# A change to a kernel

A Trainium2 kernel in raw Bass. Each change is traced through the code before it is run; then its result is given, and at the end why.

## The inputs

The reference program's inputs, by name, type and shape:

~~~text
L0_attn_x: float32 [8, 1024, 128]
L0_attn_ln_w: float32 [128]
L0_attn_ln_b: float32 [128]
L0_attn_in_proj_w: float32 [128, 800]
L0_attn_conv_w: float32 [512, 4]
L0_attn_conv_b: float32 [512]
L0_attn_dt_bias: float32 [32]
L0_attn_A_log: float32 [32]
L0_attn_D_skip: float32 [32]
L0_attn_rms_w: float32 [256]
L0_attn_out_proj_w: float32 [256, 128]
L0_attn_mlp_w1: float32 [128, 512]
L0_attn_mlp_b1: float32 [512]
L0_attn_mlp_w2: float32 [512, 128]
L0_attn_mlp_b2: float32 [128]
L0_ffn_Wr: float32 [128, 8]
L0_ffn_br: float32 [8]
L0_ffn_W1: float32 [8, 128, 512]
L0_ffn_b1: float32 [8, 512]
L0_ffn_W2: float32 [8, 512, 128]
L0_ffn_b2: float32 [8, 128]
~~~

## The kernel

This version passes the check below. Parts that the changes do not touch are left out, as marked.

~~~python
from contextlib import ExitStack
import concourse.bass as bass
from concourse import mybir
F32 = mybir.dt.float32
BF16 = mybir.dt.bfloat16
I32 = mybir.dt.int32
U32 = mybir.dt.uint32
ALU = mybir.AluOpType
ACT = mybir.ActivationFunctionType
AX = mybir.AxisListType
P = 128
SEQS, LEN, D = 8, 1024, 128
STEPS = LEN // P
TILES = SEQS * STEPS
TOKENS = SEQS * LEN
# ... lines 16 to 24 left out
EXPERTS = 8
CAP = -(-12 * TOKENS // (10 * EXPERTS))
# ... lines 27 to 34 left out
FAR = 65536.0
def need(eng, sem, t, back=0):
    value = t + 1 - back
    if not isinstance(value, int) or value > 0:
        eng.wait_ge(sem, value)
carrier = [None]
def need_apart(eng, sem, t, back=0):
    need(eng, sem, t, back)
# ... lines 43 to 60 left out
def build(nc, x, ln_w, ln_b, in_proj_w, conv_w, conv_b, dt_bias, A_log, D_skip, rms_w, out_proj_w,
# ... lines 62 to 65 left out
    with ExitStack() as ctx:
# ... lines 67 to 71 left out
        def sem(name):
            s = nc.alloc_semaphore(name=name)
            stage_sems.append(s)
            return s
# ... lines 76 to 121 left out
        with ExitStack() as st:
            st.callback(stage_over)
            def sbt(name, shape, dt=F32):
                return st.enter_context(nc.sbuf_tensor(name, shape, dt))
# ... lines 126 to 148 left out
            pC = [pE[0][:, :], pE[1][:, :], pT[0][:, 0, :], pT[0][:, 1, :]]
            pG = [[pT[1][:, 0, :], pT[1][:, 1, :], pR[:, :], pX[:, :]], pC]
            s_x = [sem(f"n_x{g}") for g in range(STEPS)]
            (loaded, s_first, s_zrow, s_mask, s_ident, s_ones, s_masks, s_eps, s_stat, s_agg, s_root, s_sc, s_sh, s_hna, s_hc, s_hnp,
             s_turn, s_aff, s_halo, s_raw, s_raws, s_back, s_rawr, s_min, s_exp, s_ln, s_a, s_neg, s_dt, s_da, s_pc, s_post, s_pre,
             s_pg, s_gap, s_fin, s_all, s_fold) = (
                 sem("n_" + n) for n in (
# ... lines 156 to 167 left out
            def _(sp):
# ... lines 169 to 184 left out
                for dst, src in loads:
                    sp.dma_start(dst, src).then_inc(loaded, 16)
# ... lines 187 to 196 left out
            def _(g_):
# ... lines 198 to 208 left out
                def keep(ap, base, step, chan, cmp=ALU.is_ge, fill=0.0):
                    nonlocal n
                    g_.affine_select(out=ap, in_=ap, compare_op=cmp, fill=fill, base=base,
                                     pattern=[[step, ap.shape[-1]]], channel_multiplier=chan).then_inc(s_mask, 1)
# ... lines 213 to 225 left out
                def apply(g):
# ... lines 227 to 230 left out
                    g_.tensor_tensor(hc[:, :, :], xall[:, t, :], mv[:, t, 0:1].broadcast_to(wide), ALU.subtract).then_inc(s_hc, 1)
# ... lines 232 to 250 left out
            def _(pe):
# ... lines 252 to 275 left out
                def sums(q):
# ... lines 277 to 279 left out
                    pe.matmul(pC[q], centre[:, :], flat(da, q), start=True, stop=True).then_inc(s_pc, 1)
                def gaps(h):
# ... lines 282 to 290 left out
                    rows_of(3, c1 - QC // 2, c2 - QC // 2, 3, 0, True).then_inc(s_pg, 1)
                    pe.wait_ge(s_pg, 2 * h + 1)
# ... lines 293 to 299 left out
                    i.then_inc(s_pg, 1)
# ... lines 301 to 323 left out
            def _(a):
                first = [(lnw[:, :], ln_w.rearrange("(p a) -> p a", a=1)),
# ... lines 326 to 330 left out
                for dst, src in first:
                    a.dma_start(dst, src).then_inc(s_first, 16)
                a.wait_ge(s_eps, 2)
                a.activation(warm[:, :], eps[:, :], ACT.Sqrt, bias=eps2[:, 0:1])
                def root(g):
                    need(a, s_agg, g)
                    a.activation(sd2[:, group(g)], mv[:, group(g), 1], ACT.Sqrt, bias=eps2[:, 0:1], scale=1.0 + EPS).then_inc(s_root, 1)
# ... lines 338 to 351 left out
                def kept(q):
                    need(a, s_raw, q)
                    need(a, s_back, q, 2)
                    a.activation(raws[:, q % 2, :], pR[:, :], ACT.Copy).then_inc(s_raws, 1)
                def exp(q):
                    need(a, s_min, q)
                    a.activation(flat(work, q), flat(work, q), ACT.Exp).then_inc(s_exp, 1)
                def ln(q):
                    need(a, s_exp, q)
                    a.activation(flat(work, q), flat(work, q), ACT.Ln, bias=1.0).then_inc(s_ln, 1)
                def powers(q):
                    need(a, s_pc, q)
                    a.activation(flat(pre, q), pC[q], ACT.Exp, scale=-1.0).then_inc(s_pre, 1)
                    a.activation(flat(post, q), pC[q], ACT.Exp).then_inc(s_post, 1)
# ... lines 366 to 378 left out
                a.activation(sd1[:, :], mv[:, :, 1], ACT.Sqrt, bias=eps[:, 0:1]).then_inc(s_root, 1)
# ... lines 380 to 390 left out
                for h in range(2):
                    a.wait_ge(s_pg, 2 * h + 2)
# ... lines 393 to 395 left out
            def _(v):
# ... lines 397 to 414 left out
                def biased(q):
                    need(v, s_back, q)
                    v.tensor_tensor(dt[:, QT * q:QT * (q + 1), :], pX[:, :].rearrange("p (b h) -> p b h", h=HEADS),
                                    dtb[:, :].unsqueeze(1).broadcast_to([P, QT, HEADS]), ALU.add).then_inc(s_rawr, 1)
# ... lines 419 to 422 left out
                def decay(q):
                    need(v, s_ln, q)
                    v.scalar_tensor_tensor(out=flat(dt, q), in0=flat(dt, q), scalar=0.0, in1=flat(work, q),
                                           op0=ALU.max, op1=ALU.add).then_inc(s_dt, 1)
                    need(v, s_dt, q)
                    v.tensor_tensor(da[:, QT * q:QT * (q + 1), :], dt[:, QT * q:QT * (q + 1), :],
                                    aneg[:, :].unsqueeze(1).broadcast_to([P, QT, HEADS]), ALU.mult).then_inc(s_da, 1)
# ... lines 430 to 465 left out
        with ExitStack() as st:
            st.callback(stage_over)
            G2 = 2
            PAIRS = TILES // G2
# ... lines 470 to 472 left out
            def sbt(name, shape, dt=F32):
                return st.enter_context(nc.sbuf_tensor(name, shape, dt))
# ... lines 475 to 501 left out
            (s_z0, s_ptx, s_ptb, s_xt, s_bt, s_bs, s_cs, s_pg, s_gm, s_xa, s_dx, s_ps, s_sa, s_ua, s_sb, s_st, s_py, s_y1,
             s_y2, s_pz, s_zs, s_yg, s_sq, s_pyt, s_yt, s_po, s_o) = (sem("s_" + n) for n in (
                 "zero", "ptx", "ptb", "xt", "bt", "bs", "cs", "pg", "gm", "xa", "dx", "ps", "sa", "ua", "sb", "st", "py", "y1",
                 "y2", "pz", "zs", "yg", "sq", "pyt", "yt", "po", "o"))
            s_u, s_tap0, s_tap1, s_tap2, s_tap3 = ([sem(f"s_{n}{m}") for m in range(4)] for n in ("u", "ta", "tb", "tc", "td"))
            s_tap = [s_tap0, s_tap1, s_tap2, s_tap3]
            s_far, s_ext, s_inv, s_all, s_row = (sem("s_" + n) for n in ("far", "ext", "inv", "all", "row"))
# ... lines 509 to 529 left out
            def _(g):
# ... lines 531 to 535 left out
                def scale(p):
# ... lines 537 to 539 left out
                def skip(p):
                    need(g, s_y2, p, 4)
                    g.tensor_tensor(dx[:, p % 4, :].rearrange("p (t h c) -> p t h c", t=G2, c=HD),
                                    xt[:, p % 2, :].rearrange("p (t h c) -> p t h c", t=G2, c=HD),
                                    dskip[:, :].unsqueeze(1).unsqueeze(3).broadcast_to([P, G2, HEADS, HD]), ALU.mult).then_inc(s_dx, 1)
                def gated(p):
# ... lines 546 to 548 left out
                    g.tensor_tensor(y2[:, :], y1[:, p % 2, :], dx[:, p % 4, :], ALU.add).then_inc(s_y2, 1)
# ... lines 550 to 557 left out
            def _(pe):
# ... lines 559 to 581 left out
                def gram(p):
# ... lines 583 to 588 left out
                    i.then_inc(s_pg, 1)
# ... lines 590 to 639 left out
            def _(a):
                def first_tap(m):
                    def stage(p):
# ... lines 643 to 650 left out
                        a.activation(by_tile(cv[:, p % 2, m, :]), columns(m)[:, :, 0:P], ACT.Identity,
                                     bias=tap_b[:, m:m + 1], scale=tap_w[:, m, 0:1]).then_inc(s_tap[0][m], 1)
# ... lines 653 to 674 left out
                def turned(p):
                    need(a, s_pyt, p)
                    need(a, s_po, p, 2)
                    a.activation(yt[:, p % 2, :], pO[:, 0:WI], ACT.Copy).then_inc(s_yt, 1)
                def squares(p):
                    for t in range(G2):
                        need(a, s_sq, G2 * p + t, G2)
                        a.activation(sq[:, t, :], yg[:, p % 2, INNER * t:INNER * (t + 1)], ACT.Square,
                                     accum_out=ssq[:, G2 * p + t:G2 * p + t + 1]).then_inc(s_sq, 1)
                def projected(p):
# ... lines 685 to 687 left out
                    a.activation(proj[:, G2 * p:G2 * (p + 1), :].rearrange("p t d -> p (t d)"), pO[:, 0:W], ACT.Copy).then_inc(s_o, 1)
# ... lines 689 to 691 left out
            def _(v):
                def taps(m0):
                    def stage(p):
                        for tap in range(1, TAPS):
                            for m in (m0, m0 + 1):
                                need(v, s_tap[tap - 1][m], p)
                                v.scalar_tensor_tensor(out=by_tile(cv[:, p % 2, m, :]), in0=columns(m)[:, :, tap:tap + P],
                                                       scalar=tap_w[:, m, tap:tap + 1], in1=by_tile(cv[:, p % 2, m, :]),
                                                       op0=ALU.mult, op1=ALU.add).then_inc(s_tap[tap][m], 1)
# ... lines 701 to 706 left out
                def add_a(p):
                    need(v, s_ps, p)
                    need(v, s_sa, p)
                    v.tensor_tensor(pS[0][:, 0:WI], sa[:, p % 3, :], pS[0][:, 0:WI], ALU.add).then_inc(s_ua, 1)
# ... lines 711 to 714 left out
                def add_b(p):
                    need(v, s_sb, p)
                    v.tensor_tensor(mine(p), sB[:, p % 2, :], pS[1][:, 0:WI], ALU.add).then_inc(s_st, 1)
# ... lines 718 to 743 left out
                v.tensor_scalar(steep[0:1, :], farthest[0:1, :], STEEP, None, ALU.is_gt).then_inc(s_all, 1)
        is_steep = nc.values_load(steep[0:1, 0:1], min_val=0, max_val=1,
                                  skip_runtime_bounds_check_because="a comparison wrote it")
        with nc.If(is_steep > 0):
            with ExitStack() as st:
                st.callback(stage_over)
                def sbt(name, shape, dt=F32):
                    return st.enter_context(nc.sbuf_tensor(name, shape, dt))
# ... lines 752 to 766 left out
                (s_masks, s_const, s_done, s_u, s_tap, s_xs, s_b, s_c, s_z, s_pz, s_ptr, s_xt, s_bt, s_da, s_sums, s_exp, s_pg,
                 s_g, s_xd, s_xr, s_dx, s_ud, s_pd, s_ed, s_w, s_py, s_pi, s_ps, s_dec, s_ya, s_yb, s_yc, s_yg, s_pyt, s_yt,
                 s_po) = (sem("g_" + n) for n in (
# ... lines 770 to 772 left out
                s_dts = sem("g_dts")
# ... lines 774 to 797 left out
                def _(pe):
                    pe.wait_ge(s_masks, 4)
                    with pe.Fori(0, TILES) as t:
# ... lines 801 to 821 left out
                        pe.matmul(pG[:, 0:P], bs[:, :], cs[:, :], start=True, stop=True).then_inc(s_pg, 1)
# ... lines 823 to 830 left out
                        pe.matmul(pS[:, 0:INNER], cs[:, :], at_tile(state, t & (SEQS - 1)), start=True, stop=True).then_inc(s_pi, 1)
# ... lines 832 to 843 left out
                def _(a):
                    with a.Fori(0, TILES) as t:
                        need(a, s_u, t)
                        for m in range(4):
                            i = a.activation(cv[:, m, :], pU[m // 2][:, XBLK * (m % 2):XBLK * (m % 2) + P], ACT.Identity,
                                             bias=tap_b[:, m:m + 1], scale=tap_w[:, m, 0:1])
# ... lines 850 to 856 left out
                        a.activation(cs[:, :], cv[:, 3, :], ACT.Silu).then_inc(s_c, 1)
# ... lines 858 to 861 left out
                        i.then_inc(s_exp, 1)
# ... lines 863 to 866 left out
                        a.activation(yt[:, :], pO[:, 0:2 * P], ACT.Copy).then_inc(s_yt, 1)
                        a.activation(sq[:, :], yg[:, :], ACT.Square, accum_out=ssq[:, bass.ds(t, 1)]).then_inc(s_done, 1)
                        need(a, s_po, t)
                        a.activation(at_tile(proj, t), pO[:, 2 * P:3 * P], ACT.Copy).then_inc(s_done, 1)
                @block.vector
                def _(v):
# ... lines 873 to 877 left out
                    with v.Fori(0, TILES) as t:
                        need(v, s_u, t)
                        v.tensor_copy(xs[:, :], xT[:, bass.ds(t, 1), HALO:XBLK].rearrange("p a c -> p (a c)")).then_inc(s_xs, 1)
                        v.tensor_copy(da_t[:, :], at_tile(das, t)).then_inc(s_da, 1)
                        for tap in range(1, TAPS):
                            v.wait_ge(s_tap, 4 * t + tap)
                            for m in range(4):
                                c0 = XBLK * (m % 2) + tap
                                i = v.scalar_tensor_tensor(out=cv[:, m, :], in0=pU[m // 2][:, c0:c0 + P], scalar=tap_w[:, m, tap:tap + 1],
                                                           in1=cv[:, m, :], op0=ALU.mult, op1=ALU.add)
# ... lines 888 to 891 left out
                        need(v, s_exp, t)
                        need(v, s_xd, t)
                        v.tensor_tensor(heads(xr[:, :]), heads(xd[:, :]), over_channels(e_after[:, :]), ALU.mult).then_inc(s_xr, 1)
                        need(v, s_pg, t)
                        v.tensor_tensor(gram_[:, :], pG[:, 0:P], upto[:, :], ALU.mult).then_inc(s_g, 1)
                        need_apart(v, s_g, t)
                        with v.Fori(0, HEADS) as h:
                            v.tensor_scalar(ud[:, :], upto[:, :], da_t[:, bass.ds(h, 1)], None, ALU.mult).then_inc(s_ud, 1)
                            v.wait_ge(s_ed, HEADS * t + h + 1)
                            v.tensor_tensor(wt[:, :], ed[:, :], gram_[:, :], ALU.mult).then_inc(s_w, 1)
                        need(v, s_pi, t)
                        v.tensor_tensor(heads(y0[:, :]), heads(pS[:, 0:INNER]), over_channels(e_upto[:, :]), ALU.mult).then_inc(s_ya, 1)
                        need(v, s_ya, t)
                        v.tensor_tensor(y1[:, :], y0[:, :], pY[:, 0:INNER], ALU.add).then_inc(s_yb, 1)
                        need(v, s_yb, t)
                        v.tensor_tensor(y2[:, :], y1[:, :], dx[:, :], ALU.add).then_inc(s_yc, 1)
# ... lines 908 to 914 left out
                        v.tensor_tensor(mine, decayed[:, :], pS[:, INNER:2 * INNER], ALU.add).then_inc(s_done, 1)
        with ExitStack() as st:
# ... lines 917 to 919 left out
            def sbt(name, shape, dt=F32):
                return st.enter_context(nc.sbuf_tensor(name, shape, dt))
# ... lines 922 to 941 left out
            s_x = [sem(f"m_x{k}") for k in range(2)]
            (s_r, s_res, s_h0, s_h0b, s_pT, s_hT, s_ph, s_h1a, s_h1b, s_pm, s_at, s_un, s_x1, s_xl, s_keep, s_px, s_xlT, s_pl,
             s_lg, s_hn, s_extra) = (sem("m_" + n) for n in (
                 "r", "res", "h0", "h0b", "pT", "hT", "ph", "h1a", "h1b", "pm", "at", "un", "xone", "xl", "keep", "px",
                 "xlT", "pl", "lg", "hn", "extra"))
            s_ph2 = sem("m_ph2")
            s_extra2 = sem("m_extra2")
            s_st = [sem(f"m_st{i}") for i in range(3)]
            s_var = [sem(f"m_var{i}") for i in range(3)]
            s_sd = [sem(f"m_sd{i}") for i in range(3)]
            s_rs = [sem(f"m_rs{i}") for i in range(3)]
# ... lines 953 to 957 left out
            def _(sp):
                for k in range(2):
                    sp.dma_start(rows[:, bass.ds(SEQS * k, SEQS), 0:D], x_v[k]).then_inc(s_x[k], 16)
                with sp.Fori(1, STEPS // 2) as j:
                    for k in range(2):
                        sp.wait_ge(s_x[k], 16 * j)
                        sp.dma_start(rows[:, bass.ds(2 * SEQS * j + SEQS * k, SEQS), 0:D],
                                     x_v[bass.ds(2 * j + k, 1)].rearrange("a p b d -> p (a b) d")).then_inc(s_x[k], 16)
            def tiles(ap, g):
                return ap[:, bass.ds(G * g, G), :]
            @block.gpsimd
            def _(g_):
                def residual_bias(g, m):
                    need_apart(g_, s_h0, g)
                    need_apart(g_, s_at, g, 8)
                    g_.tensor_tensor(h0b[:, m], h0[:, m % NB], b2row[:, :].unsqueeze(1).broadcast_to([P, G, D]), ALU.add).then_inc(s_h0b, 1)
                def add_x(g, m):
                    need_apart(g_, s_un, g)
                    g_.tensor_tensor(tiles(x1, g), rows[:, bass.ds(G * g, G), 0:D], un[:, m % NB], ALU.add).then_inc(s_x1, 1)
                def keep(g, m):
                    need_apart(g_, s_xl, g)
                    g_.tensor_copy(rows[:, bass.ds(G * g, G), 0:D], xl[:, m % NB]).then_inc(s_keep, 1)
# ... lines 980 to 984 left out
            def _(a):
                def root(n):
                    def stage(g, m):
# ... lines 988 to 990 left out
                        a.activation(sd[:, n, k], mv[:, n, k, :, 1], ACT.Sqrt, bias=eps[:, 0:1]).then_inc(s_sd[n], 1)
                    return stage
                def centre_x(g, m):
                    a.wait_ge(s_x[m // 4], 16 * (g // 8 + 1) if isinstance(g, int) else 16 * ((g - m) >> 3) + 16)
                    need(a, s_h0, g, NB)
                    for i in range(G):
                        t = bass.ds(G * g + i, 1)
                        ins = a.activation(res[:, m % NB, i, :], rows[:, t, 0:D].rearrange("p a d -> p (a d)"), ACT.Identity, bias=minus_m[:, t], scale=rstd[:, t])
                    ins.then_inc(s_res, 1)
                def turned(g, m):
                    need(a, s_pT, g)
                    need(a, s_ph, g, NB)
                    a.activation(hT[:, m % NB, :], pT[:, 0:N], ACT.Identity, bias=lnb[:, 0:1], scale=lnw[:, 0:1]).then_inc(s_hT, 1)
                def relus(g, m):
                    need(a, s_pm, g, NB)
                    for half_, (ready, done) in enumerate(((s_ph, s_h1a), (s_ph2, s_h1b))):
                        need(a, ready, g)
                        for c in range(2 * half_, 2 * half_ + 2):
                            ins = a.activation(h1[:, m % NB, c, :], pH[half_][:, N * (c % 2):N * (c % 2 + 1)], ACT.Relu,
                                               bias=b1_col[:, c:c + 1])
                        ins.then_inc(done, 1)
                def turned_xl(g, m):
                    need(a, s_px, g)
                    need(a, s_pl, g, NB)
                    a.activation(xlT[:, m % NB, :], pX[:, 0:N], ACT.Copy).then_inc(s_xlT, 1)
                a.activation(sd_y[:, :], ssq[:, :], ACT.Sqrt, bias=eps[:, 0:1], scale=1.0 / INNER).then_inc(s_extra2, 1)
# ... lines 1017 to 1019 left out
            def _(v):
                def x1_of(g):
                    return lambda i: x1[:, bass.ds(G * g + i, 1), :].rearrange("p a d -> p (a d)")
# ... lines 1023 to 1037 left out
                def normed(n, dst, src, k, done):
                    for i in range(G):
                        ins = v.tensor_scalar(dst[:, k, i, :], src(i), mv[:, n, k, i, 0:1], rs[:, n, k, i:i + 1],
                                              ALU.subtract, ALU.mult)
# ... lines 1042 to 1048 left out
                def residual(g, m):
# ... lines 1050 to 1053 left out
                    for i in range(G):
                        t = bass.ds(G * g + i, 1)
                        ins = v.scalar_tensor_tensor(out=h0[:, k, i, :], in0=proj[:, t, :].rearrange("p a d -> p (a d)"),
                                                     scalar=root_y[:, t], in1=res[:, k, i, :], op0=ALU.mult, op1=ALU.add)
# ... lines 1058 to 1062 left out
                def mlp_out(g, m):
# ... lines 1064 to 1066 left out
                    v.tensor_tensor(at[:, m % NB].rearrange("p a d -> p (a d)"), pM[m % 2][:, 0:N], h0b[:, m].rearrange("p a d -> p (a d)"), ALU.add).then_inc(s_at, 1)
# ... lines 1068 to 1076 left out
                def logit(g, m):
                    need(v, s_pl, g)
                    v.tensor_tensor(tiles(logits, g), pL[:, 0:G * EXPERTS].rearrange("p (a e) -> p a e", e=EXPERTS),
                                    brow[:, :].unsqueeze(1).broadcast_to([P, G, EXPERTS]), ALU.add).then_inc(s_lg, 1)
# ... lines 1081 to 1092 left out
            def _(pe):
# ... lines 1094 to 1099 left out
                def up(g, m):
                    need(pe, s_hT, g)
                    for half_, (done, free) in enumerate(((s_ph, s_h1a), (s_ph2, s_h1b))):
                        need(pe, free, g, 1)
                        for c in range(2):
                            f = 2 * half_ + c
                            ins = pe.matmul(pH[half_][:, N * c:N * (c + 1)], w_m1[:, P * f:P * (f + 1)], hT[:, m % NB, :], start=True, stop=True)
# ... lines 1107 to 1125 left out
                    for i in range(G):
                        ins = pe.matmul(pL[:, EXPERTS * i:EXPERTS * (i + 1)], xlT[:, m % NB, P * i:P * (i + 1)], w_r[:, :], start=True, stop=True)
                    ins.then_inc(s_pl, 1)
                skewed8(pe, [(5, down), (3, up), (12, route), (2, turn), (11, turn_xl)])
        with ExitStack() as st:
            st.callback(stage_over)
            def sbt(name, shape, dt=F32):
                return st.enter_context(nc.sbuf_tensor(name, shape, dt))
            def pst(name, shape=[P, 512]):
                return st.enter_context(nc.psum_tensor(name, shape, F32))
            E = EXPERTS
            pr, eq, w, gt_, f1, f2, gates, selq = (sbt("r_" + n, [P, TILES, E]) for n in (
                "pr", "eq", "w", "gt", "f1", "f2", "gates", "selq"))
            rev = sbt("r_rev", [P, E])
            mx, sm, m1, m2, wm = (sbt("r_" + n, [P, TILES]) for n in ("mx", "sm", "m1", "m2", "wm"))
            slot, part_i = (sbt("r_" + n, [P, TILES], I32) for n in ("slot", "part"))
            col_of, lane_of, high = (sbt("r_" + n, [P, 2 * TILES, 2], BF16) for n in ("col", "lane", "high"))
            cols, lanes = sbt("r_cols", [P, COLS], BF16), sbt("r_lanes", [P, P], BF16)
            own = sbt("r_own", [P, 1])
            SET = 4
            SETS = 2 * TILES // SET
            hot = sbt("r_hot", [P, 4, SET, P], BF16)
            here = sbt("r_here", [P, 4, SET, COLS], BF16)
            digits = sbt("r_digits", [P, 4, SET, 2, COLS], BF16)
            acc, vals, vacant = sbt("r_acc", [P, 2, COLS]), sbt("r_vals", [P, COLS]), sbt("r_vacant", [P, COLS])
            pL = pst("r_pL")
            s_hot, s_mm, s_rows = sem("r_hot"), sem("r_mm"), sem("r_rows")
            s_here, s_high, s_low, s_bits = (sem("r_" + n) for n in ("here", "high", "low", "bits"))
# ... lines 1154 to 1173 stand in the diff
                    stage(0, k)
                with eng.Fori(1, SETS // 4 - 1) as j:
                    for k in range(4):
                        stage(j, k)
                for k in range(4):
                    stage(SETS // 4 - 1, k)
            def twice(ap, i, width):
                return ap[:, bass.ds(SET * i, SET), :].unsqueeze(2).broadcast_to([P, SET, width // 2, 2])
            def counted(ap, width):
                return ap[:, :].rearrange("p (c two) -> p c two", two=2).unsqueeze(1).broadcast_to([P, SET, width // 2, 2])
            def paired(ap):
                return ap.rearrange("p s (c two) -> p s c two", two=2)
            def over_e(ap):
                return ap.unsqueeze(2).broadcast_to([P, TILES, E])
            def by_chunk(ap, q):
                return ap.rearrange("p (h q b) e -> p q e b h", h=2, q=4)[:, q]
            @block.gpsimd
            def _(g):
                g.memset(full[:, :], 1.0).then_inc(s_c, 1)
                g.memset(same_e[:, :], 1.0).then_inc(s_c, 1)
                g.iota(rev[:, :], [[-1, E]], base=E, channel_multiplier=0, allow_small_or_imprecise_dtypes=True).then_inc(s_c, 1)
                for c in range(2):
                    g.iota(high[:, TILES * c:TILES * (c + 1), :], [[1, STEPS], [STEPS, SEQS], [0, 2]], base=1 + TILES * c, channel_multiplier=0,
                           allow_small_or_imprecise_dtypes=True)
                g.iota(cols[:, :], [[1, COLS]], base=0, channel_multiplier=0, allow_small_or_imprecise_dtypes=True)
                g.iota(lanes[:, :], [[1, P]], base=0, channel_multiplier=0, allow_small_or_imprecise_dtypes=True)
                g.iota(own[:, :], [[0, 1]], base=0, channel_multiplier=1, allow_small_or_imprecise_dtypes=True).then_inc(s_c, 1)
                g.memset(base[:, :], -1.0).then_inc(s_c, 1)
                g.wait_ge(s_c, 5)
                n = 5
                se = same_e[:, :].rearrange("p (e c) -> p e c", c=16)
                for b_, s_, m_ in ((0, -16, 1), (15, 16, -1)):
                    g.affine_select(out=se, in_=se, compare_op=ALU.is_ge, fill=0.0, base=b_, pattern=[[s_, E], [0, 16]],
                                    channel_multiplier=m_).then_inc(s_c, 1)
                    n += 1
                    g.wait_ge(s_c, n)
                g.affine_select(out=before[:, :], in_=same_e[:, :], compare_op=ALU.is_ge, fill=0.0, base=-1,
                                pattern=[[1, P]], channel_multiplier=-1).then_inc(s_c, 1)
                for e in range(1, E):
# ... lines 1213 to 1222 stand in the diff
                sp.wait_ge(s_go, 2)
                for step in range(STEPS):
                    sp.dma_start(rows_d[step], rows[:, SEQS * step:SEQS * (step + 1), :]).then_inc(s_rows, 16)
                sp.wait_ge(s_rows, 16 * STEPS)
            @block.scalar
# ... lines 1228 to 1233 stand in the diff
                    need(a, s_here, i)
                    a.activation(digits[:, k, :, 1, :], here[:, k], ACT.Identity, scale=own[:, 0:1]).then_inc(s_low, 1)
                sets(a, low_digit)
            @block.tensor
            def _(pe):
                for q in range(4):
# ... lines 1240 to 1248 stand in the diff
                pe.wait_ge(s_pos, 1)
                for q in range(4):
                    pe.transpose(pI[:, P * q:P * (q + 1)], pos[:, P * q:P * (q + 1)], ident[:, :]).then_inc(s_pi, 1)
                def place(j, k):
                    i = 4 * j + k
                    need(pe, s_hot, i)
                    need(pe, s_high, i)
                    need(pe, s_low, i)
                    for u in range(SET):
                        first, last = (isinstance(i, int) and (i, u) == x for x in ((0, 0), (SETS - 1, SET - 1)))
                        ins = pe.matmul(pL[:, 0:2 * COLS], hot[:, k, u, :], digits[:, k, u].rearrange("p d c -> p (d c)"),
                                        start=first, stop=last)
                    ins.then_inc(s_mm, 1)
                sets(pe, place)
            @block.vector
            def _(v):
                chain = [0]
                def link(ins):
                    chain[0] += 1
                    ins.then_inc(s_v, 1)
                    v.wait_ge(s_v, chain[0])
                def best(src, top, first, weight):
                    link(v.tensor_reduce(top, src, AX.X, ALU.max))
                    link(v.tensor_tensor(eq[:, :, :], src, over_e(top), ALU.is_equal))
                    link(v.tensor_tensor(w[:, :, :], eq[:, :, :], rev[:, :].unsqueeze(1).broadcast_to([P, TILES, E]), ALU.mult))
                    link(v.tensor_reduce(weight, w[:, :, :], AX.X, ALU.max))
                    link(v.tensor_tensor(first, w[:, :, :], over_e(weight), ALU.is_equal))
                v.wait_ge(s_c, 5)
                link(v.tensor_reduce(mx[:, :], logits[:, :, :], AX.X, ALU.max))
                v.tensor_tensor(eq[:, :, :], logits[:, :, :], over_e(mx[:, :]), ALU.subtract).then_inc(s_ex, 1)
                v.wait_ge(s_exp, 1)
                link(v.tensor_reduce(sm[:, :], pr[:, :, :], AX.X, ALU.add))
                link(v.reciprocal(mx[:, :], sm[:, :]))
                link(v.tensor_tensor(pr[:, :, :], pr[:, :, :], over_e(mx[:, :]), ALU.mult))
                best(pr[:, :, :], m1[:, :], f1[:, :, :], wm[:, :])
                link(v.scalar_tensor_tensor(out=gt_[:, :, :], in0=f1[:, :, :], scalar=-2.0, in1=pr[:, :, :], op0=ALU.mult, op1=ALU.add))
                best(gt_[:, :, :], m2[:, :], f2[:, :, :], wm[:, :])
                link(v.tensor_tensor(selq[:, :, :], f1[:, :, :], f2[:, :, :], ALU.add))
                link(v.tensor_tensor(gates[:, :, :], pr[:, :, :], selq[:, :, :], ALU.mult))
                link(v.scalar_tensor_tensor(out=gates[:, :, :], in0=selq[:, :, :], scalar=-1.0, in1=gates[:, :, :],
                                            op0=ALU.add, op1=ALU.add))
                for q in range(4):
# ... lines 1291 to 1328 stand in the diff
                v.tensor_copy(ends[:, 0:1], scg[:, 511:512]).then_inc(s_end, 1)
# ... lines 1330 to 1351 stand in the diff
                    link(v.tensor_copy(col_of[:, TILES * c:TILES * (c + 1), :], part_i[:, :].unsqueeze(2).broadcast_to([P, TILES, 2])))
                def mark(j, k):
                    i = 4 * j + k
                    need(v, s_low, i, 4)
                    v.tensor_tensor(paired(here[:, k]), counted(cols, COLS), twice(col_of, i, COLS), ALU.is_equal).then_inc(s_here, 1)
                    need(v, s_mm, i, 4)
                    v.tensor_tensor(paired(hot[:, k]), counted(lanes, P), twice(lane_of, i, P), ALU.is_equal).then_inc(s_hot, 1)
                    need(v, s_here, i)
                    v.tensor_tensor(paired(digits[:, k, :, 0, :]), paired(here[:, k]), twice(high, i, COLS), ALU.mult).then_inc(s_high, 1)
                sets(v, mark)
                v.wait_ge(s_mm, SETS)
                link(v.tensor_copy(acc[:, :, :].rearrange("p d c -> p (d c)"), pL[:, 0:2 * COLS]))
                link(v.scalar_tensor_tensor(out=vals[:, :], in0=acc[:, 0, :], scalar=float(P), in1=acc[:, 1, :],
                                            op0=ALU.mult, op1=ALU.add))
                link(v.tensor_scalar(vals[:, :], vals[:, :], -float(P), None, ALU.add))
                link(v.tensor_scalar(vacant[:, :], acc[:, 0, :], 0.0, FAR + P, ALU.is_equal, ALU.mult))
                link(v.tensor_scalar(is_other[:, :], vals[:, :], float(TOKENS), None, ALU.is_ge))
                link(v.tensor_scalar(is_first[:, :], is_other[:, :], -1.0, 1.0, ALU.mult, ALU.add))
                link(v.tensor_tensor(acc[:, 1, :], vals[:, :], vacant[:, :], ALU.add))
                link(v.tensor_copy(choice_of[:, :], acc[:, 1, :]))
                link(v.scalar_tensor_tensor(out=vals[:, :], in0=is_other[:, :], scalar=-float(TOKENS), in1=vals[:, :],
                                            op0=ALU.mult, op1=ALU.add))
                link(v.tensor_scalar(vals[:, :], vals[:, :], 0.0, None, ALU.max))
                link(v.tensor_copy(token_of[:, :], vals[:, :]))
        with ExitStack() as st:
            st.callback(stage_over)
            G = ROWS // P
            TOTAL = EXPERTS * ESTEPS
            RING = 2 * ESTEPS
            LAG = 6
            def sbt(name, shape, dt=F32):
                return st.enter_context(nc.sbuf_tensor(name, shape, dt))
# ... lines 1384 to 1404 left out
            s_in = [sem(f"c_in{g}") for g in range(GROUPS)]
            (s_ys2, s_st, s_var, s_sd, s_rs, s_sh, s_yna, s_ynv, s_ot, s_out) = (
                sem("c_" + n) for n in ("ys", "st", "var", "sd", "rs", "shift", "yna", "ynv", "ot", "out"))
# ... lines 1408 to 1420 left out
            s_we = [sem("e_we0"), sem("e_we1")]
            s_xg = [sem(f"e_xg{k}") for k in range(RING)]
            s_scat = [sem(f"e_scat{k}") for k in range(RING)]
            (s_g1, s_g2, s_gate, s_pt, s_xgT, s_ph0, s_ph1, s_h0, s_h1, s_po, s_ys, s_yo) = (
                sem("e_" + n) for n in ("g1", "g2", "gate", "pt", "xgT", "ph0", "ph1", "h0", "h1", "po", "ys", "yo"))
# ... lines 1426 to 1458 left out
            def _(g):
                def fetch(n):
# ... lines 1461 to 1463 left out
                    for i in range(G):
                        g.indirect_dma_start(xg[:, n % RING, i, :], None, table,
                                             bass.IndirectOffsetOnAxis(ap=token_of[:, G * n + i:G * n + i + 1], axis=0),
                                             bounds_check=TOKENS - 1, oob_is_err=False).then_inc(s_xg[n % RING], 16)
                def leave(n):
                    need(g, s_yo, n)
                    for i in range(G):
                        g.indirect_dma_start(choice, bass.IndirectOffsetOnAxis(ap=choice_of[:, G * n + i:G * n + i + 1], axis=0),
# ... lines 1472 to 1475 left out
                def add_x1(n):
                    need(g, s_yna, n)
                    need(g, s_ynv, n)
                    g.tensor_tensor(ys[:, n], ys[:, n], x1[:, CG * n:CG * (n + 1), :], ALU.add).then_inc(s_ot, 1)
                in_turn(GROUPS, [(0, add_x1)])
            @block.tensor
            def _(pe):
# ... lines 1483 to 1488 left out
                def up(n):
                    weights(pe, n)
                    need(pe, s_xgT, n)
                    for half_, (done, free) in enumerate(((s_ph0, s_h0), (s_ph1, s_h1))):
                        need(pe, free, n, 2)
                        for c in range(2):
                            f = 2 * half_ + c
                            ins = pe.matmul(pH[n % 2][half_][:, ROWS * c:ROWS * (c + 1)], we1[:, expert(n), P * f:P * (f + 1)],
# ... lines 1497 to 1509 left out
            def _(a):
                def silus(n):
                    weights(a, n)
                    need(a, s_po, n, 2)
                    for half_, (src, done) in enumerate(((s_ph0, s_h0), (s_ph1, s_h1))):
                        need(a, src, n)
                        for c in range(2):
                            f = 2 * half_ + c
                            ins = a.activation(hb[:, n % 2, f, :], pH[n % 2][half_][:, ROWS * c:ROWS * (c + 1)], ACT.Silu,
                                               bias=be1[:, expert(n), f:f + 1])
                        ins.then_inc(done, 1)
                staged([(0, silus)])
                def rooted(g):
                    need(a, s_var, g)
                    a.activation(c_sd[:, g, :], c_mv[:, g, :, 1], ACT.Sqrt, bias=eps[:, 0:1]).then_inc(s_sd, 1)
                def normal(g):
                    need(a, s_sh, g)
                    for i in range(CG - 1):
                        ins = a.activation(ys[:, g, i, :], ys[:, g, i, :], ACT.Identity, bias=c_sh[:, g, i:i + 1], scale=c_rs[:, g, i:i + 1])
# ... lines 1529 to 1531 left out
            def _(v):
                def gates_of(n):
# ... lines 1534 to 1540 left out
                    v.tensor_tensor(gate[:, k, :], g1[:, k, :], g2[:, k, :], ALU.add).then_inc(s_gate, 1)
# ... lines 1542 to 1545 left out
                def results(n):
# ... lines 1547 to 1549 left out
                    v.tensor_tensor(ysum[:, n % 2], pO[n % 2][:, 0:ROWS].rearrange("p (g d) -> p g d", g=G),
                                    be2[:, expert(n), :].unsqueeze(1).broadcast_to([P, G, D]), ALU.add).then_inc(s_ys, 1)
# ... lines 1552 to 1559 left out
                def moments(g):
                    v.wait_ge(s_in[g], 32)
                    v.tensor_tensor(ys[:, g], ys[:, g], yb[:, g], ALU.add).then_inc(s_ys2, 1)
# ... lines 1563 to 1572 left out
                def inverse(g):
# ... lines 1574 to 1580 left out
                    v.tensor_scalar(ys[:, g, i, :], ys[:, g, i, :], c_mv[:, g, i, 0:1], c_rs[:, g, i:i + 1],
                                    ALU.subtract, ALU.mult).then_inc(s_ynv, 1)
# ... lines 1583 to 1602 left out
~~~

## The check

Each version is built for the chip and then run in the instruction-level simulator with its race detector on. The run must end, and the outputs must be finite and agree with the reference within bounds. A version can fail by a data race, a semaphore race, a deadlock, NaN or inf, wrong values, a read of memory that it has not written, or a refusal by the build. The simulator fills memory that was never written with NaN and refuses most reads of bytes that still belong to an earlier tile.

## Change 1, to the kernel above

~~~diff
--- before.py
+++ after.py
@@ -1154,20 +1154,30 @@
             gq = sbt("r_gq", [P, 4, P])
             gT, above, same, scg, sce, pos, full = (sbt("r_" + n, [P, 512]) for n in (
                 "gT", "above", "same", "scg", "sce", "pos", "full"))
-            thr, pick = (sbt("r_" + n, [P, 1], I32) for n in ("thr", "pick"))
-            cand = sbt("r_cand", [P, 3], I32)
-            cnt, reach, digit = sbt("r_cnt", [P, 3]), sbt("r_reach", [P, 3]), sbt("r_digit", [P, 1])
+            hi_i, lo_i = (sbt("r_" + n, [P, 512], I32) for n in ("hi_i", "lo_i"))
+            hi, lo, fine = (sbt("r_" + n, [P, 512]) for n in ("hi", "lo", "fine"))
+            signs = sbt("r_signs", [P, 2, 512], BF16)
+            cand, later, found = (sbt("r_" + n, [P, 4]) for n in ("cand", "later", "found"))
+            cnt_v, cnt_a, half = (sbt("r_" + n, [P, 2]) for n in ("cnt_v", "cnt_a", "half"))
+            reach, digit = sbt("r_reach", [P, 4]), sbt("r_digit", [P, 1])
             ends = sbt("r_ends", [P, 2])
-            offs = sbt("r_offs", [P, 5])
+            offs = sbt("r_offs", [P, 7])
             base = sbt("r_base", [P, 1])
-            same_e = sbt("r_same_e", [P, P])
+            same_e, half_e = sbt("r_same_e", [P, P]), sbt("r_half_e", [P, P])
             before = sbt("r_before", [P, P])
             pG, pC, pI = pst("r_pG"), pst("r_pC"), pst("r_pI")
-            s_c, s_v, s_ex, s_exp, s_q, s_pg, s_cnt, s_tot, s_end, s_off, s_pos, s_pi, s_go = (
-                sem("r_" + n) for n in ("c", "v", "ex", "exp", "q", "pg", "cnt", "tot", "end", "off", "pos", "pi", "go"))
-            s_pick, s_thr, s_digit, s_cand = (sem("r_" + n) for n in ("pick", "thr", "digit", "cand"))
-            PAIRS = 15
-            options = sbt("r_options", [P, PAIRS + 1, 3], I32)
+            s_c, s_v, s_ex, s_exp, s_q, s_pg, s_tot, s_end, s_off, s_pos, s_pi, s_go = (
+                sem("r_" + n) for n in ("c", "v", "ex", "exp", "q", "pg", "tot", "end", "off", "pos", "pi", "go"))
+            s_digit, s_cand, s_later, s_found, s_cnt_v, s_cnt_a, s_hi, s_low_i, s_lo, s_fine, s_half = (
+                sem("r_" + n) for n in ("digit", "cand", "later", "found", "cnt_v", "cnt_a", "hi", "low_i", "lo", "fine", "half_"))
+            LOW = 7
+            COARSE, FINE = 10, 4
+            ROUNDS = COARSE + FINE
+            unit = [1.0] * COARSE + [2.0 ** -LOW] * FINE
+            step = [5.0 ** (COARSE - 1 - i) for i in range(COARSE)] + [5.0 ** (FINE - 1 - i) * 2.0 ** -LOW for i in range(FINE)]
+            start_of = [(step[i], 2 * step[i], unit[i] / 2 - 3 * step[i], unit[i] / 2 - 4 * step[i]) for i in range(ROUNDS)]
+            starts = sbt("r_starts", [P, ROUNDS, 4])
+            moves = sbt("r_moves", [P, ROUNDS, 4])
             block = st.enter_context(nc.Block())
             def sets(eng, stage):
                 for k in range(4):
@@ -1213,10 +1223,15 @@
                     g.affine_select(out=base[:, :], in_=base[:, :], compare_op=ALU.is_ge, fill=REGION * e - 1.0,
                                     base=16 * e - 1, pattern=[[0, 1]], channel_multiplier=-1).then_inc(s_c, 1)
                     g.wait_ge(s_c, n + 1 + e)
-                for b in range(PAIRS):
-                    for o in range(3):
-                        g.memset(options[:, b, o:o + 1], (o + 1) << (2 * (PAIRS - 1 - b)))
-                g.memset(options[:, PAIRS, :], 0).then_inc(s_bits, 1)
+                g.memset(half[:, :], 512.0)
+                g.wait_ge(s_c, n + E)
+                g.tensor_scalar(half_e[:, :], same_e[:, :], 0.5, None, ALU.mult).then_inc(s_half, 1)
+                for i in range(ROUNDS):
+                    for o in range(4):
+                        g.memset(starts[:, i, o:o + 1], start_of[i][o])
+                    g.memset(moves[:, i, 0:2], step[i])
+                    ins = g.memset(moves[:, i, 2:4], -step[i])
+                ins.then_inc(s_bits, 1)
             @block.sync
             def _(sp):
                 rows_d = table.rearrange("(b s p) c -> s p b c", s=STEPS, p=P)
@@ -1228,6 +1243,17 @@
             def _(a):
                 a.wait_ge(s_ex, 1)
                 a.activation(pr[:, :, :], eq[:, :, :], ACT.Exp).then_inc(s_exp, 1)
+                a.wait_ge(s_low_i, 1)
+                a.activation(lo[:, :], lo_i[:, :], ACT.Copy, scale=2.0 ** -LOW).then_inc(s_lo, 1)
+                def counted_above(i):
+                    need(a, s_cand, i)
+                    a.wait_ge(*((s_hi, 1) if i < COARSE else (s_fine, 1)))
+                    src = hi if i < COARSE else fine
+                    for o in range(2):
+                        ins = a.activation(signs[:, o, :], src[:, :], ACT.Sign, bias=cand[:, 2 + o:3 + o], accum_out=cnt_a[:, o:o + 1])
+                    ins.then_inc(s_cnt_a, 1)
+                for i in range(ROUNDS):
+                    counted_above(i)
                 def low_digit(j, k):
                     i = 4 * j + k
                     need(a, s_mm, i, 4)
@@ -1240,9 +1266,14 @@
                     pe.wait_ge(s_q, q + 1)
                     pe.transpose(pG[:, P * q:P * (q + 1)], gq[:, q, :], ident[:, :]).then_inc(s_pg, 1)
                 pe.wait_ge(s_c, 15)
-                with pe.Fori(0, PAIRS) as i:
-                    pe.wait_ge(s_cnt, i + 1)
-                    pe.matmul(pC[:, 0:3], same_e[:, :], cnt[:, :], start=True, stop=True).then_inc(s_tot, 1)
+                pe.wait_ge(s_half, 1)
+                for i in range(ROUNDS):
+                    need(pe, s_digit, i, 1)
+                    pe.matmul(pC[:, 2:4], half_e[:, :], half[:, :], start=True, stop=False)
+                    need(pe, s_cnt_a, i)
+                    pe.matmul(pC[:, 2:4], half_e[:, :], cnt_a[:, :], start=False, stop=True)
+                    need(pe, s_cnt_v, i)
+                    pe.matmul(pC[:, 0:2], same_e[:, :], cnt_v[:, :], start=True, stop=True).then_inc(s_tot, 1)
                 pe.wait_ge(s_end, 2)
                 pe.matmul(pC[:, 0:2], before[:, :], ends[:, :], start=True, stop=True)
                 pe.matmul(pC[:, 2:4], same_e[:, :], ends[:, :], start=True, stop=True).then_inc(s_off, 1)
@@ -1291,38 +1322,66 @@
                     v.tensor_copy(gq[:, q, :].rearrange("p (e b h) -> p e b h", e=E, h=2), by_chunk(gates[:, :, :], q)).then_inc(s_q, 1)
                 v.tensor_copy(rows[:, :, D], m1[:, :]).then_inc(s_go, 1)
                 v.tensor_copy(rows[:, :, D + 1], m2[:, :]).then_inc(s_go, 1)
-                v.memset(thr[:, :], 0)
+                v.memset(found[:, :], 0.0).then_inc(s_found, 1)
                 v.wait_ge(s_bits, 1)
-                v.tensor_copy(cand[:, :], options[:, 0, :]).then_inc(s_cand, 1)
+                v.tensor_copy(cand[:, :], starts[:, 0, :]).then_inc(s_cand, 1)
+                v.tensor_copy(later[:, :], starts[:, 1, :]).then_inc(s_later, 1)
                 v.wait_ge(s_pg, 4)
                 link(v.tensor_copy(gT[:, :], pG[:, :]))
-                def search(i):
+                v.tensor_scalar(hi_i[:, :], gT[:, :].bitcast(I32), LOW, None, ALU.arith_shift_right).then_inc(s_v, 1)
+                chain[0] += 1
+                v.tensor_scalar(lo_i[:, :], gT[:, :].bitcast(I32), (1 << LOW) - 1, None, ALU.bitwise_and).then_inc(s_low_i, 1)
+                v.wait_ge(s_v, chain[0])
+                v.tensor_copy(hi[:, :], hi_i[:, :]).then_inc(s_hi, 1)
+                def counts(i):
                     need(v, s_cand, i)
-                    for o in range(3):
-                        ins = v.tensor_scalar((above, same, pos)[o][:, :], gT[:, :], cand[:, o:o + 1].bitcast(F32), 0.0, ALU.is_ge, ALU.add,
-                                              accum_out=cnt[:, o:o + 1])
-                    ins.then_inc(s_cnt, 1)
+                    src = hi if i < COARSE else fine
+                    for o in range(2):
+                        ins = v.tensor_scalar((above, same)[o][:, :], src[:, :], cand[:, o:o + 1], 0.0, ALU.is_ge, ALU.add,
+                                              accum_out=cnt_v[:, o:o + 1])
+                    ins.then_inc(s_cnt_v, 1)
+                def proceed(i):
+                    v.scalar_tensor_tensor(out=found[:, :], in0=moves[:, i, :], scalar=digit[:, 0:1], in1=found[:, :],
+                                           op0=ALU.mult, op1=ALU.add).then_inc(s_found, 1)
+                def look_ahead(i):
+                    need(v, s_found, i + (i >= COARSE))
+                    v.tensor_tensor(later[:, :], found[:, :], starts[:, i + 1, :], ALU.add).then_inc(s_later, 1)
+                def decide(i):
                     need(v, s_tot, i)
-                    v.tensor_scalar(reach[:, :], pC[:, 0:3], float(CAP), 0.0, ALU.is_ge, ALU.add,
+                    v.tensor_scalar(reach[:, :], pC[:, 0:4], float(CAP), 0.0, ALU.is_ge, ALU.add,
                                     accum_out=digit[:, :]).then_inc(s_digit, 1)
                     need(v, s_digit, i)
-                    v.scalar_tensor_tensor(out=pick[:, :], in0=digit[:, :], scalar=1.0,
-                                           in1=options[:, bass.ds(i, 1), 0:1].rearrange("p a b -> p (a b)"),
-                                           op0=ALU.mult, op1=ALU.mult).then_inc(s_pick, 1)
-                    need(v, s_pick, i)
-                    v.tensor_tensor(thr[:, :], thr[:, :], pick[:, :], ALU.bitwise_or).then_inc(s_thr, 1)
-                    need(v, s_thr, i)
-                    v.tensor_tensor(cand[:, :], thr[:, :].broadcast_to([P, 3]),
-                                    options[:, bass.ds(i + 1, 1), :].rearrange("p a b -> p (a b)"),
-                                    ALU.bitwise_or).then_inc(s_cand, 1)
-                with v.Fori(0, PAIRS // 3) as j:
-                    for u in range(3):
-                        search(3 * j + u)
-                v.wait_ge(s_cnt, PAIRS)
-                t = thr[:, :].bitcast(F32)
-                v.tensor_scalar(above[:, :], gT[:, :], t, None, ALU.is_gt).then_inc(s_v, 1)
+                def next_cand(i):
+                    need(v, s_later, i - (i >= COARSE))
+                    v.scalar_tensor_tensor(out=cand[:, :], in0=moves[:, i, :], scalar=digit[:, 0:1], in1=later[:, :],
+                                           op0=ALU.mult, op1=ALU.add).then_inc(s_cand, 1)
+                v.wait_ge(s_hi, 1)
+                for first, last in ((0, COARSE - 1), (COARSE, ROUNDS - 1)):
+                    for i in range(first, last + 1):
+                        counts(i)
+                        if i > first:
+                            proceed(i - 1)
+                            if i < last:
+                                look_ahead(i)
+                            else:
+                                need(v, s_found, i + (i >= COARSE))
+                        decide(i)
+                        if i < last:
+                            next_cand(i)
+                    proceed(last)
+                    need(v, s_found, last + (2 if last >= COARSE else 1))
+                    if last < ROUNDS - 1:
+                        v.wait_ge(s_lo, 1)
+                        v.scalar_tensor_tensor(out=fine[:, :], in0=hi[:, :], scalar=found[:, 0:1], in1=lo[:, :],
+                                               op0=ALU.subtract, op1=ALU.add).then_inc(s_fine, 1)
+                        v.tensor_copy(cand[:, :], starts[:, COARSE, :]).then_inc(s_cand, 1)
+                        v.tensor_copy(later[:, :], starts[:, COARSE + 1, :]).then_inc(s_later, 1)
+                        v.wait_ge(s_fine, 1)
+                        v.memset(found[:, :], 0.0).then_inc(s_found, 1)
+                t = found[:, 0:1]
+                v.tensor_scalar(above[:, :], fine[:, :], t, None, ALU.is_gt).then_inc(s_v, 1)
                 chain[0] += 1
-                link(v.tensor_scalar(same[:, :], gT[:, :], t, None, ALU.is_equal))
+                link(v.tensor_scalar(same[:, :], fine[:, :], t, None, ALU.is_equal))
                 v.tensor_tensor_scan(scg[:, :], full[:, :], above[:, :], 0.0, ALU.mult, ALU.add).then_inc(s_v, 1)
                 chain[0] += 1
                 link(v.tensor_tensor_scan(sce[:, :], full[:, :], same[:, :], 0.0, ALU.mult, ALU.add))
@@ -1330,22 +1389,25 @@
                 v.tensor_copy(ends[:, 1:2], sce[:, 511:512]).then_inc(s_end, 1)
                 v.wait_ge(s_off, 1)
                 link(v.tensor_copy(offs[:, 0:4], pC[:, 0:4]))
-                link(v.tensor_scalar(offs[:, 4:5], offs[:, 2:3], -1.0, float(CAP), ALU.mult, ALU.add))
-                link(v.tensor_scalar(sce[:, :], sce[:, :], offs[:, 1:2], None, ALU.add))
-                link(v.scalar_tensor_tensor(out=same[:, :], in0=sce[:, :], scalar=offs[:, 4:5], in1=same[:, :], op0=ALU.is_le, op1=ALU.mult))
+                link(v.tensor_tensor(offs[:, 4:5], offs[:, 2:3], offs[:, 1:2], ALU.add))
+                v.tensor_scalar(offs[:, 5:6], offs[:, 4:5], -1.0, float(CAP), ALU.mult, ALU.add).then_inc(s_v, 1)
+                chain[0] += 1
+                link(v.tensor_tensor(offs[:, 6:7], offs[:, 0:1], offs[:, 1:2], ALU.add))
+                link(v.tensor_scalar(offs[:, 6:7], offs[:, 6:7], base[:, 0:1], -FAR, ALU.add, ALU.add))
+                v.scalar_tensor_tensor(out=same[:, :], in0=sce[:, :], scalar=offs[:, 5:6], in1=same[:, :], op0=ALU.is_le,
+                                       op1=ALU.mult).then_inc(s_v, 1)
+                chain[0] += 1
+                link(v.scalar_tensor_tensor(out=scg[:, :], in0=sce[:, :], scalar=offs[:, 5:6], in1=scg[:, :], op0=ALU.min, op1=ALU.add))
                 link(v.tensor_tensor(same[:, :], same[:, :], above[:, :], ALU.add))
-                link(v.tensor_scalar(sce[:, :], sce[:, :], offs[:, 4:5], None, ALU.min))
-                link(v.scalar_tensor_tensor(out=scg[:, :], in0=scg[:, :], scalar=offs[:, 0:1], in1=sce[:, :], op0=ALU.add, op1=ALU.add))
-                link(v.tensor_scalar(scg[:, :], scg[:, :], base[:, 0:1], -FAR, ALU.add, ALU.add))
-                link(v.tensor_tensor(scg[:, :], scg[:, :], same[:, :], ALU.mult))
-                v.tensor_scalar(pos[:, :], scg[:, :], FAR, None, ALU.add).then_inc(s_pos, 1)
+                v.scalar_tensor_tensor(out=pos[:, :], in0=scg[:, :], scalar=offs[:, 6:7], in1=same[:, :], op0=ALU.add,
+                                       op1=ALU.mult).then_inc(s_pos, 1)
                 for q in range(4):
                     v.wait_ge(s_pi, 4)
                     link(v.tensor_copy(by_chunk(gates[:, :, :], q), pI[:, P * q:P * (q + 1)].rearrange("p (e b h) -> p e b h", e=E, h=2)))
                 for c, f in enumerate((f1, f2)):
                     link(v.tensor_tensor(w[:, :, :], f[:, :, :], gates[:, :, :], ALU.mult))
                     link(v.tensor_reduce(mx[:, :], w[:, :, :], AX.X, ALU.add))
-                    link(v.tensor_copy(slot[:, :], mx[:, :]))
+                    link(v.tensor_scalar(slot[:, :], mx[:, :], FAR, None, ALU.add))
                     link(v.tensor_scalar(part_i[:, :], slot[:, :], P - 1, None, ALU.bitwise_and))
                     link(v.tensor_copy(lane_of[:, TILES * c:TILES * (c + 1), :], part_i[:, :].unsqueeze(2).broadcast_to([P, TILES, 2])))
                     link(v.tensor_scalar(part_i[:, :], slot[:, :], 7, None, ALU.logical_shift_right))
~~~

### Trace

1. Hunks, in order.
 - Declarations: int32 `thr/pick/options` go. `hi_i, lo_i, hi, lo, fine` ([P,512]), `signs`, four-wide `cand/later/found`, `cnt_v/cnt_a`, `half_e`, `starts`, `moves` and new semaphores come; `offs` grows to 7.
 - GpSimd: fills `half`, `half_e`, `starts`, `moves`; increments `s_half`, `s_bits`.
 - ScalarE: `lo`, then 14 rounds of `counted_above`.
 - TensorE: three matmuls per round into `pC[:, 0:4]`.
 - VectorE: the bitwise search becomes 10 coarse and 4 fine rounds in radix 5.
 - VectorE tail: `offs` algebra, `pos` without FAR, and FAR added at `slot`.

2. GpSimd writers. `n` ends at 7, `before` brings `s_c` to 8, and seven `base` selects bring it to 15. `g.wait_ge(s_c, n + E)` is 15, so it is met and `same_e` is complete before `half_e` reads it. Is `half` covered, having no increment? It precedes `half_e` on GpSimd, and each Q7 core starts its next share after finishing its own; the Trainium skill (GPSIMD Engine Reference) says completion needs all eight cores, so `s_half` covers both. `s_bits` sits on the last memset and covers `starts` and `moves`; VectorE waits for it before reading either.

3. Arithmetic of the coarse key. Gates are probabilities up to 1.0, or -1.0 when unselected. 0x3F800000 >> 7 is 8323072; 0xBF800000 shifted arithmetically is -8454144. Both lie under 2^24, so `hi` is exact in fp32. Steps are 5^9 down to 1 and reach 5^10 - 1 = 9765624, above 8323072.

4. Are ScalarE's half-unit biases exact? Column 2 holds 0.5 - found - 3*step. Below 8388608 fp32 has spacing 0.5, so it is exact. A candidate above that rounds, for example -9374999.5, but no `hi` exceeds 8323072 and the sign is -1 either way. `found` never passes a value some key reached. The skill states that scale and bias are one fused multiply-add with a single rounding, so the sign is right, and it is never taken of zero.

5. Counting. `accum_out` of Sign over 512 elements gives 2a - 512. TensorE adds `half_e` times 512 and `half_e` times `cnt_a`: 0.5*(512 + 2a - 512) = a per partition, summed over the expert's 16 partitions. Columns 0 and 1 use `same_e` on VectorE's direct counts. `reach` sums four monotone tests, so `digit` is 0 to 4.

6. Does a third `start=True` in the same bank destroy columns 2:4? The order is start on 2:4, accumulate on 2:4, then start on 0:2. The PSUM page says a starting matmul clears bits, not data, over the bank; group 2:4 has already had its accumulate, so its data stands. The next round starts 2:4 afresh. `s_tot` rises on the last matmul, and the Tensor page has matmuls complete in order.

7. PSUM and count buffers across rounds. `need(pe, s_digit, i, 1)` waits for value i: none at 0, 1 at round 1, 13 at round 13. So round i+1 writes `pC` only after VectorE's read in `decide(i)` ends. `cnt_v` is rewritten by `counts(i+1)`, after `decide(i)` waited for `s_tot`; `cnt_a` is rewritten after `s_cand` i+2, which descends from the same wait. No bank meeting remains.

8. `s_cand` by hand: 1 at the start, nine `next_cand` calls (0 to 8) give 10, the transition 11, and calls 10, 11, 12 give 14. `need(…, s_cand, i)` asks i+1: 1, 10 at round 9, 11 at round 10, 14 at round 13. All match on both engines.

9. `s_later`: 1, eight `look_ahead` calls (1 to 8) give 9, the transition 10, calls 11 and 12 give 12. `next_cand(0)` asks 1, (8) asks 9, (10) asks 10 through the correction, (12) asks 12. Exact.

10. `s_found`: memset 1; `proceed(0..8)` reach 10; `proceed(9)` 11; the second memset 12; `proceed(10)` 13, (12) 15, (13) 16. `look_ahead(1)` asks 2, (8) asks 9, round 9 asks 10, after it 11; `look_ahead(11)` asks 13, round 13 asks 15, the end 16. No wait is short or unreachable.

11. Could `proceed(10)` read `found` before its second memset lands? No wait names 12. The memset precedes `counts(10)` on VectorE's strict FIFO; `decide(10)` waits for TensorE, which waited for `s_cnt_v` from `counts(10)`, and then `s_digit` is waited. `counts(10)` and `decide(10)` come after the memset on VectorE and these waits show them complete, so the write is ordered. The first memset has the same cover through the `s_v` links and round 0.

12. `digit` and `later` overwrites. `decide(i)` rewrites `digit` after the `s_found` wait that ends `proceed(i-1)`, and after `counts(i)` waited for `next_cand(i-1)`. `look_ahead` rewrites `later` behind that same `s_cand` wait. In the transition, ScalarE's reads of `cand` ended before `s_tot` 10.

13. Transition. VectorE waits for `s_lo`, which ScalarE posts before its rounds after `s_low_i`; no cycle. `fine` = (hi - found) + lo. Near the threshold it is exact to 1/128; far values round but keep their side. Fine steps cover 624 units against 128 needed, and the threshold lies in 0 to 127/128 because fewer than CAP keys have hi at least found + 1. ScalarE and VectorE both wait for `s_fine` before reading `fine`, and `memset(found)` follows that wait too. The order of (hi, lo) for non-negative floats is the order of the floats, so `above` and `same` equal the former masks.

14. Tail. `offs5` = CAP - offs2 - offs1, so sce <= offs5 is the former test. min(sce, offs5) + offs1 is the former minimum, and offs6 = offs0 + offs1 + base - FAR. `pos` = (rank + base - FAR) or 0. The one-hot `f` sums it and `slot` adds FAR: the old value in both cases, in exact integers. `offs5` and `same` carry bare `s_v` increments, but the following `link` waits for the larger count, so each is complete before its later readers.

15. Legality and names. Sign writes bf16 while the accumulator goes to fp32; `lo` takes an int32 input with an immediate scale; the pointer scalars are fp32. The Trainium skill gives the accumulator as fp32 sums. Net semaphores are six more. SBUF grows by about 13 KiB; the stage's total cannot be formed because other lines are left out. The local `step` loop in the sync function shadows the list only there.

16. Weighing. No failure follows from any step. The riskiest access is the shared `pC` bank with its split groups, closed by `need(pe, s_digit, i, 1)` and by `s_tot` on the last matmul. What is left is a builder objection to an operand form or to space. The forecast is that the version passes.

Verdict before the run: it passes the check (chance of passing: 85 in 100).

### Result

The version passed the check. It also gave the right result on a Trainium2 chip.

## Why change 1 passed

A near version failed with a data race:

~~~text
RaceCondition: Single-core race (core 0)
WRITE(r_digit) without proper synchronization with prior op READ(r_digit) which is DVE instruction #1616, but this WRITE is only synchronized with DVE instructions through #1615.
Prior Instruction I-10264 : DVE TensorScalarPtr out=[dt.float32@r_found_set:[[4, 128], [1, 4]]] in=[dt.float32@r_moves_set+32:[[56, 128], [1, 4]], dt.float32@r_digit_set:[[1, 128], [1, 1]], dt.float32@r_found_set:[[4, 128], [1, 4]]] op0=AluOpType.mult reverse0=False op1=AluOpType.add reverse1=False apply_transpose=False is_tensor_scalar_addr=False is_scalar_tensor_tensor=True is_tensor_tensor_scan=False negate_second_output=False  update:S[r_found]++1
[cut]
~~~

From that version to this one:

~~~diff
--- before.py
+++ after.py
@@ -1364,4 +1364,6 @@
                             if i < last:
                                 look_ahead(i)
+                            else:
+                                need(v, s_found, i + (i >= COARSE))
                         decide(i)
                         if i < last:
~~~

The easiest place to break is `digit` in rounds 9 and 13, the last of each phase. `proceed(i - 1)` reads `digit`, and `decide(i)` then rewrites it through `accum_out=digit[:, :]`, both on VectorE. In middle rounds `look_ahead(i)` runs `need(v, s_found, i + (i >= COARSE))` between them. In a last round it is not called, and the `else` branch makes the same wait: 10 in round 9, met by `proceed(8)`, and 15 in round 13, met by `proceed(12)`.

The near version lacks exactly that `else`. Its message names the read as the `r_found` update with `r_moves_set+32`; at four elements a round that is `proceed(8)`. The write to `r_digit` is, by the code, that of `decide(9)`. It was ordered only through #1615, while the read is #1616. The waits before it fit: `s_tot` descends from `s_cnt_v` of `counts(9)`, issued before `proceed(8)`, and so says nothing about `proceed(8)`.

The deciding rule, as the message bears it out: an earlier instruction's read on VectorE needs a wait that covers it, or an explicit drain, before a later instruction's overwrite. The near version's effect on a chip is not run; this version gave the right result on one.

The trace in hindsight. Step 12 decided it: `digit` is rewritten "after the `s_found` wait that ends `proceed(i-1)`", and step 10 has its numbers right, 10 in round 9 and 15 in round 13. Step 16 ranks the shared `pC` bank as riskiest, while the near version's run broke on `digit`.

One slip, in step 6: "a third `start=True`". A round has three matmuls but two with `start=True`; the middle one has `start=False`. The conclusion there stands.

The pass settles the doubts left in steps 15 and 16 over operand forms and space, the latter resting on left-out lines. Step 11's order for the second `memset(found)` also held under the detector.

To carry over. When a software-pipelined loop drops a helper in its last round, check whether that helper held the only wait between a read of a small buffer and its next overwrite on the same engine.
